# A change to a kernel

A Trainium2 kernel in Tile for eight cores. Each change is traced through the code before it is run; then its result is given, and at the end why.

## The inputs

From the reference program:

~~~python
kernel_name = 'mk_decoder_preln_d1_seqx_r4_a8357d'
~~~

The reference program's inputs, by name, type and shape, before any split over the cores:

~~~text
x: bfloat16 [32, 100, 256]
ctx_768: bfloat16 [32, 361, 192]
L0_attn_mu_x: bfloat16 [256]
L0_attn_W_x1: bfloat16 [160, 256]
L0_attn_W_x2: bfloat16 [256, 160]
L0_attn_x_bias: bfloat16 [5, 256]
L0_attn_W_r: bfloat16 [128, 256]
L0_attn_W_k: bfloat16 [128, 256]
L0_attn_W_v: bfloat16 [256, 256]
L0_attn_W_g: bfloat16 [256, 256]
L0_attn_A_w: bfloat16 [64, 256]
L0_attn_B_w: bfloat16 [128, 64]
L0_attn_b_w: bfloat16 [128]
L0_attn_bonus: bfloat16 [4, 32]
L0_attn_gn_weight: bfloat16 [256]
L0_attn_gn_bias: bfloat16 [256]
L0_attn_W_o: bfloat16 [256, 256]
L0_xattn_Wq: bfloat16 [256, 256]
L0_xattn_bq: bfloat16 [256]
L0_xattn_Wk: bfloat16 [192, 256]
L0_xattn_bk: bfloat16 [256]
L0_xattn_Wv: bfloat16 [192, 256]
L0_xattn_bv: bfloat16 [256]
L0_xattn_Wo: bfloat16 [256, 256]
L0_xattn_bo: bfloat16 [256]
L0_ffn_Wr: bfloat16 [8, 256]
L0_ffn_W1: bfloat16 [8, 1024, 256]
L0_ffn_W2: bfloat16 [8, 256, 512]
~~~

## The kernel

This version passes the check below. Parts that the changes do not touch are left out, as marked.

~~~python
import numpy as np
import ml_dtypes
import concourse.bass as bass
import concourse.tile as tile
from concourse import mybir
BF = mybir.dt.bfloat16
F32 = mybir.dt.float32
U16 = mybir.dt.uint16
ALU = mybir.AluOpType
ACT = mybir.ActivationFunctionType
AX = mybir.AxisListType
NB, T, D = 4, 100, 256
NT = NB * T
NKV = 361
KT = [(0, 128), (128, 128), (256, 105)]
LV = [128, 64, 32, 16, 8, 4]
def input_shard_spec():
    ax = ("core_a", "core_b", "hbm")
    return {"x": (ax, None, None), "ctx_768": (ax, None, None)}
def _decay_matrix():
    m = np.zeros((128, len(LV) * T), np.float32)
    for l, blk in enumerate(LV):
        c = blk // 2
        for t in range(T):
            mid = (t // blk) * blk + c
            if t >= mid:
                m[mid:t, l * T + t] = -1.0
            else:
                m[t + 1:min(mid, T), l * T + t] = -1.0
    return m.astype(ml_dtypes.bfloat16)
def _masks():
    s = (np.arange(128) % 32)[:, None]
    t = np.arange(32)[None, :]
    out = []
    for blk in (16, 8, 4):
        c = blk // 2
        out.append((s // blk == t // blk) & (s % blk < c) & (t % blk >= c))
    out.append((s // 2 == t // 2) & (s <= t))
    m = np.stack(out, 1)
    return m.reshape(128, 4 * 32)
# ... lines 41 to 71 left out
class VT:
    n = 0
    def __init__(self, pool, shape, dt, name, tag, bufs, psum):
        self.pool, self.shape, self.dt, self.name, self.tag, self.bufs, self.psum = pool, list(shape), dt, name, tag, bufs, psum
        self.F = int(np.prod(shape[1:]))
        self.idx = np.arange(shape[0] * self.F, dtype=np.int32).reshape(shape)
        self.acc, self.real, self.ops, self.live = [], None, [], False
        VT.n += 1
        self.order = VT.n
    def __getitem__(self, k):
        return FA(self, [], self.idx, self.dt)[k]
    def get(self):
        if self.real is None:
            self.real = self.pool.tile(self.shape, self.dt, name=self.name, tag=self.tag, bufs=self.bufs)
        return self.real
class FA:
    def __init__(self, vt, chain, idx, dt):
        self.vt, self.chain, self.idx, self.dt = vt, chain, idx, dt
    @property
    def shape(self):
        return self.idx.shape
    def _mk(self, c, idx, dt=None):
        return FA(self.vt, self.chain + [c], idx, dt or self.dt)
    def __getitem__(self, k):
        return self._mk(lambda a: a[k], self.idx[k])
    def rearrange(self, p, **kw):
        return self._mk(lambda a: a.rearrange(p, **kw), _rearr(self.idx, p, kw))
    def unsqueeze(self, d):
        return self._mk(lambda a: a.unsqueeze(d), np.expand_dims(self.idx, d))
    def broadcast_to(self, s):
        return self._mk(lambda a: a.broadcast_to(s), np.broadcast_to(self.idx, s))
    def bitcast(self, dt):
        return self._mk(lambda a: a.bitcast(dt), self.idx, dt)
    def get(self):
        a = self.vt.get()
        for c in self.chain:
            a = c(a)
        return a
    def region(self):
        v, F = self.idx, self.vt.F
        p0, p1 = int(v.flat[0]) // F, int(v[-1].flat[0]) // F
        m = np.zeros(F, bool)
        m[v[0].ravel() % F] = True
        return p0, p1, int.from_bytes(np.packbits(m).tobytes(), "big")
    def free(self):
        return int(np.prod(self.idx.shape[1:]))
class Pool_:
    def __init__(self, pool, bufs, psum=False):
        self.pool, self.bufs, self.psum = pool, bufs, psum
    def tile(self, shape, dt, name=None, tag=None, bufs=None):
        return VT(self.pool, shape, dt, name, tag or name, bufs or self.bufs, self.psum)
class Op:
    pass
class Rec:
    def __init__(self, tc, handles):
        self.dummy, self.fill0, self.slack, self.thr, self.extra, self.pace = None, 1000.0, 100.0, 3400.0, 2, 4200.0
        self.tc, self.ops, self.last, self.brk, self.bias, self.stage, self.handles = tc, [], None, False, 0, "", handles
    def eng(self, key, flex=False):
        return _Eng(self, key, self.handles[key], flex)
    def affine(self, out, in_, scale, bias):
        n = out.free()
        v = sum(isinstance(q, FA) for q in (scale, bias))
        def fn(use):
            sc, bi = _g(scale), _g(bias)
            if use == "S":
                self.handles["S"].activation(out.get(), in_.get(), ACT.Identity, scale=sc, bias=bi)
            elif isinstance(scale, FA):
                self.handles["V"].tensor_scalar(out=out.get(), in0=in_.get(), scalar1=sc, scalar2=bi, op0=ALU.mult, op1=ALU.add)
            else:
                self.handles["V"].tensor_scalar(out=out.get(), in0=in_.get(), scalar1=bi, scalar2=None, op0=ALU.add)
        alts = {"V": 66.0 + n / (0.96 if in_.dt == F32 else 1.92) + 62.0 * v, "S": 51.0 + n / 1.2 + 93.0 * v}
        self.add("V", fn, [in_] + [q for q in (scale, bias) if isinstance(q, FA)], [out], alts["V"], 120.0, alts=alts)
    def copy(self, out, in_):
        n = out.free()
        def fn(use):
            if use == "S":
                self.handles["S"].copy(out=out.get(), in_=in_.get())
            else:
                self.handles["V"].tensor_copy(out=out.get(), in_=in_.get())
        self.add("V", fn, [in_], [out], 66.0 + n / 0.96, 110.0, alts={"V": 66.0 + n / (0.96 if in_.dt == F32 else 1.92), "S": 51.0 + n / 1.2})
    def collective(self, every, mine, cost=5000.0):
        def fn(use):
            ev, mg = every[:].get(), mine.get()
            with self.tc.collective(replica_groups=[list(range(8))], shared_outs=[ev], sems=1) as cc:
                (recv,) = cc.sems
                cc.remote_dma_broadcast_einops(ev, mg, remote_sem=recv, repeat="R p f -> S p R f")
                cc.wait_inc(recv, 16, acquire=[ev])
        self.add("G", fn, [mine], [every[:]], cost, 300.0)
    def add(self, key, fn, reads, writes, cost, lat, dma=False, tab=None, alts=None, w=0.0, cfg=None):
# ... lines 161 to 163 left out
        if o is None:
            o = Op()
            o.key, o.fns, o.cost, o.lat, o.deps, o.tab, o.alts, o.tiles, o.n = key, [], 0.0, lat, set(), tab, alts, set(), len(self.ops)
            o.w, o.fill, o.ftile, o.cfg0, o.cfg = 0.0, 0, None, cfg, cfg
            o.bias, o.done, o.dma, o.stage = self.bias, None, dma, self.stage
            self.ops.append(o)
        self.last, self.brk = o, False
        o.fns.append(fn)
# ... lines 172 to 174 left out
        for isw, lst in ((False, reads), (True, writes)):
            for a in lst:
# ... lines 177 to 181 left out
                t.acc.append((o, isw, p0, p1, m))
                if o not in t.ops:
                    t.ops.append(o)
                o.tiles.add(t)
        return o
    def split(self):
        self.brk = True
    def run(self, seed=0):
        order = self.schedule(seed)
        self.emit(order)
    def schedule(self, seed, gap=60.0):
        ops = self.ops
        rng = np.random.default_rng(seed)
        names = sorted({o.stage for o in ops})
        off = dict(zip(names, rng.normal(0.0, 3000.0 if seed else 0.0, len(names))))
        jit = rng.normal(0.0, 300.0 if seed else 0.0, len(ops))
        for o in ops:
            o.fill, o.ftile, o.pri = 0, None, o.bias + off[o.stage] + jit[o.n]
            for t in o.tiles:
                t.live, t.end, t.leng, t.lend = False, 0.0, None, 0.0
        succ = {o: [] for o in ops}
        for o in ops:
            for d in o.deps:
                succ[d].append(o)
        for o in reversed(ops):
            o.lvl = o.cost + o.lat + max([s.lvl for s in succ[o]], default=0.0)
        nd = {o: len(o.deps) for o in ops}
        ready = {o: 0.0 for o in ops}
        avail = [o for o in ops if nd[o] == 0]
        free = {}
        tabs = "exp"
        lastcfg = None
        cols, PH, TK = {}, 8650.0, 3413.0
        tick = lambda t: int((t + PH) // TK)
        def rate(t):
            k = tick(t)
            if cols.get(k - 1, 0) < self.thr:
                return 1.62
            return 1.0 if cols.get(k - 2, 0) >= self.thr else 0.82
        def count(s, c, w):
            for k in range(tick(s), tick(s + c) + 1):
                a, b = k * TK - PH, (k + 1) * TK - PH
                cols[k] = cols.get(k, 0) + w * max(0.0, min(b, s + c) - max(a, s)) / max(c, 1.0)
        rem = {}
        for o in ops:
            for t in o.tiles:
                rem[t] = rem.get(t, 0) + 1
        pend = {}
        order = []
# ... lines 231 to 333 left out
    def restart(self):
        self.ops, self.last = [], None
    def in_order(self):
        with self.tc.nc.allow_low_precision(reason="bf16 operands of the next matmul"):
            for o in self.ops:
                for f in o.fns:
                    f(o.key)
    def emit(self, order):
        with self.tc.nc.allow_low_precision(reason="bf16 operands of the next matmul"), self.tc.manual_schedule():
            for o in order:
                for _ in range(o.fill):
                    d = self.dummy.get()
                    if o.ftile.dt == F32:
                        self.handles["PE"].matmul(o.ftile.get()[:, 0:256], d[:, 0:128], d[:, :].unsqueeze(1).broadcast_to([128, 2, 128]), start=True, stop=True)
                    else:
                        self.handles["PE"].transpose(o.ftile.get()[:, 0:128], d[:, 0:128], d[:, 0:128])
                for f in o.fns:
                    f(o.use)
    def slot_key(self, t):
        return t.tag
    def reserve(self, k):
        return 2 if k == "p1" else 0
def _g(a):
    return a.get() if isinstance(a, FA) else a
class _Eng:
    def __init__(self, rec, key, handle, flex=False):
        self.rec, self.key, self.h, self.flex = rec, key, handle, flex
    def __getattr__(self, name):
        def call(*args, **kw):
            return self.rec_op(name, args, kw)
        return call
    def rec_op(self, name, args, kw):
        pos = list(args)
        W, R = [], []
# ... lines 368 to 381 left out
        ps = any(a.vt.psum for a in W + R)
# ... lines 383 to 390 left out
        elif key == "PE":
# ... lines 392 to 396 left out
            if "tile_position" in kw:
# ... lines 398 to 400 left out
            K = pos[1].shape[0]
            up = lambda v: 32 if v <= 32 else (64 if v <= 64 else 128)
            cfg = (up(K), up(pos[1].free()))
            w = n * K / 128 * (0.25 if "tile_position" in kw and W[0].shape[0] <= 32 else 1.0)
# ... lines 405 to 424 left out
        def fn(use):
            getattr(self.rec.handles[use], name)(*[_g(a) for a in pos], **{k: _g(a) for k, a in kw.items()})
        if self.flex:
            alts = {"V": cost, "G": 184.0 + n * 1.8}
        return self.rec.add(key, fn, R, W, cost, lat, dma=dma, tab=tab, alts=alts, w=w, cfg=cfg)
def kernel(tc, ins, outs):
    nc = tc.nc
    out = outs[0]
    rec = Rec(tc, {"V": nc.vector, "S": nc.scalar, "G": nc.gpsimd, "PE": nc.tensor, "SP": nc.sync})
    V, S, G, PE, SY = (rec.eng(k) for k in ("V", "S", "G", "PE", "SP"))
    cp = lambda out, in_: rec.copy(out, in_)
    VG = rec.eng("V", flex=True)
    XG = (V, VG)
    JB = 3000
    NL = len(LV) * T
    eye = np.eye(128, dtype=np.float32)
    hm = np.zeros((128, 2), np.float32)
    hm[:, 0] = ((np.arange(128) // 16) % 2 == 0) * 0.25
    hm[:, 1] = ((np.arange(128) // 16) % 2 == 1) * 0.25
    CC = 128 + 128 + 2 + NL + 16
    one_d = nc.inline_tensor(np.ones((1, NB * NKV), np.float32).astype(ml_dtypes.bfloat16), name="c_one")
    const_d = nc.inline_tensor(np.concatenate([eye, _masks().astype(np.float32), hm, _decay_matrix().astype(np.float32),
                                           np.eye(4, dtype=np.float32).reshape(1, 16).repeat(128, 0)], 1)
                               .astype(ml_dtypes.bfloat16), name="c_all")
    with tc.tile_pool(name="w", bufs=1) as wp_, tc.tile_pool(name="a", bufs=1) as aa_, \
            tc.tile_pool(name="r", bufs=2) as rp_, \
            tc.tile_pool(name="ps", bufs=8, space=bass.MemoryType.PSUM) as pp_:
        wp, ap_, rp, pp = Pool_(wp_, 1), Pool_(aa_, 1), Pool_(rp_, 2), Pool_(pp_, 8, True)
        def ps(dt=F32, name="pt"):
            return pp.tile([128, 512 if dt == F32 else 1024], dt, tag="p1", name=name)
        mul = lambda o, a, b: V.tensor_tensor(out=o, in0=a, in1=b, op=ALU.mult)
        dum = wp.tile([128, 128], BF, name="dum")
        V.memset(dum[:], 0.0)
        rec.dummy = dum
        mhalf = wp.tile([T, 8], F32, name="mhalf")
        V.memset(mhalf[:], -0.5)
        x_sb = wp.tile([T, NB, D], BF, name="x_sb")
        xv = ins["x"].rearrange("b t c -> t b c")
        cst = wp.tile([128, CC], BF, name="cst")
        vrow = wp.tile([32, 128], BF, name="vrow")
        V.memset(vrow[:], 0.0)
        wx2n = wp.tile([128, 2, 160], BF, name="wx2n")
        bwn = wp.tile([128, 64], BF, name="bwn")
        bwT = wp.tile([65, 128], BF, name="bwT")
        ctx_n = wp.tile([128, NB, 3, 192], BF, name="ctx_n")
        wk1 = wp.tile([96, D], BF, name="wk1")
        wk2 = wp.tile([97, D], BF, name="wk2")
        wv1 = wp.tile([96, D], BF, name="wv1")
        wv2 = wp.tile([97, D], BF, name="wv2")
        wq = wp.tile([128, 2, D], BF, name="wq")
        wo = wp.tile([128, 2, D], BF, name="wo")
        bo = wp.tile([T, D], BF, name="bo")
        wrn = wp.tile([8, D], BF, name="wrn")
        ident = cst[:, 0:128]
        maskb = cst[:, 128:256].rearrange("p (l t) -> p l t", l=4)
        maski = maskb.bitcast(U16)
        decay = cst[:, 258:258 + NL]
        r2 = lambda k: ins[k].rearrange("(k p) -> k p", p=128)
        row = lambda k: ins[k].rearrange("(o c) -> o c", o=1)
        def tload(name, rows, cols, src=None):
            t = wp.tile([128, cols // 128, rows], BF, name="T" + name)
            SY.dma_start_transpose(out=t[:], in_=ins[name][:, :] if src is None else src)
            return t
        if True:
            SY.dma_start(out=x_sb[:], in_=xv)
            wx1T = tload("L0_attn_W_x1", 160, 256)
            wx2T = tload("L0_attn_W_x2", 256, 128, src=ins["L0_attn_W_x2"][:, 0:128])
            awT = tload("L0_attn_A_w", 64, 256)
            wrT = tload("L0_attn_W_r", 128, 256)
            wkT = tload("L0_attn_W_k", 128, 256)
            wvT = tload("L0_attn_W_v", 256, 256)
            wgT = tload("L0_attn_W_g", 256, 256)
            woT = tload("L0_attn_W_o", 256, 256)
# ... lines 498 to 502 left out
            for e in range(8):
                t1 = wp.tile([128, 2, 1024], BF, name="W1T%d" % e)
                SY.dma_start_transpose(out=t1[:], in_=ins["L0_ffn_W1"][e])
                W1T.append(t1)
                t2 = wp.tile([128, 4, 256], BF, name="W2T%d" % e)
                SY.dma_start_transpose(out=t2[:], in_=ins["L0_ffn_W2"][e])
                W2T.append(t2)
        S.dma_start(out=cst[:], in_=const_d[:, :])
        S.dma_start(out=wx2n[:], in_=ins["L0_attn_W_x2"].rearrange("(k p) c -> p k c", p=128))
        S.dma_start(out=bwn[:], in_=ins["L0_attn_B_w"][:, :])
        for i in range(2):
            S.dma_start(out=ctx_n[:, :, i, :], in_=ins["ctx_768"][:, i * 128:(i + 1) * 128, :].rearrange("b p c -> p b c"))
        xT = wp.tile([128, 2, NB, T + 1], BF, name="xT")
        V.memset(xT[:, :, :, 0:1], 0.0)
        KQ = wp.tile([128, 2, 2, 7, 2, 128], BF, name="KQ")
        ind = wp.tile([128, 4, 32], BF, name="ind")
        V.tensor_copy(out=ind[:].rearrange("p c (a b) -> p c a b", b=4),
                      in_=cst[:, 858:874].rearrange("p (c b) -> p c b", b=4).unsqueeze(2).broadcast_to([128, 4, 8, 4]))
        SB = wp.tile([128, 4, 128], BF, name="SB")
        for c in range(4):
            G.tensor_copy(out=SB[:, c].rearrange("p (g r) -> p g r", r=32),
                          in_=cst[:, 0:128].rearrange("p (g r) -> p g r", r=32)[:, :, c:c + 1].broadcast_to([128, 4, 32]))
        ctxT1 = wp.tile([96, NB, NKV], BF, name="ctxT1")
        ctxT2 = wp.tile([97, NB, NKV], BF, name="ctxT2")
        SY.dma_start(out=ctxT2[96:97, :, :].rearrange("p b k -> p (b k)"), in_=one_d[:, :])
        wt = wp.tile([65, NT], BF, name="wt")
        SY.dma_start(out=wt[64:65, :], in_=one_d[:, 0:NT])
        mine = wp.tile([128, NB * D], BF, name="mine")
        def ln_stats(src, g):
            st = rp.tile([T, 2, 6], F32, name="st")
            mv = rp.tile([T, 2, 2], F32, name="mv")
            rs = rp.tile([T, 2], F32, name="rs")
            for j in range(2):
                V.bn_stats(out=st[:, j, :], in_=src[:, 2 * g + j, :])
                V.bn_aggr(out=mv[:, j, :], in_=st[:, j, :])
            V.tensor_scalar(out=rs[:], in0=mv[:, :, 1], scalar1=1e-5, scalar2=None, op0=ALU.add)
            G.tensor_tensor(out=rs[:], in0=rs[:], in1=mhalf[:, 0:2], op=ALU.pow)
            return mv, rs
        def ln_T(src, g, dst, off, mv, rs, tagn):
            xn = rp.tile([T, 2, D], BF, name="xn")
            for j in range(2):
                V.tensor_scalar(out=xn[:, j, :], in0=src[:, 2 * g + j, :], scalar1=mv[:, j, 0:1], scalar2=rs[:, j:j + 1],
                                op0=ALU.subtract, op1=ALU.mult)
            pt = ps(BF)
            for k in range(2):
                for j in range(2):
                    c = (2 * k + j) * T
                    PE.transpose(pt[:, c:c + T], xn[:, j, k * 128:(k + 1) * 128], ident[0:T, 0:T])
            cp(out=dst[:, :, 2 * g:2 * g + 2, off:off + T], in_=pt[:, 0:4 * T].rearrange("p (k b t) -> p k b t", k=2, b=2))
        st1 = []
        if True:
            G.dma_start(out=vrow[0:2, :], in_=r2("L0_attn_mu_x"))
            G.dma_start(out=vrow[2:12, :], in_=ins["L0_attn_x_bias"].rearrange("n (k p) -> (n k) p", p=128))
            st1.append(ln_stats(x_sb, 0))
            G.dma_start(out=vrow[12:13, :], in_=ins["L0_attn_bonus"].rearrange("(o h) k -> o (h k)", o=1))
            G.dma_start(out=vrow[13:15, :], in_=r2("L0_attn_gn_weight"))
            G.dma_start(out=vrow[15:17, :], in_=r2("L0_attn_gn_bias"))
            G.dma_start(out=vrow[17:19, :], in_=r2("L0_xattn_bq"))
            G.dma_start(out=bwT[64:65, :], in_=row("L0_attn_b_w"))
            st1.append(ln_stats(x_sb, 1))
            G.dma_start(out=ctx_n[0:105, :, 2, :], in_=ins["ctx_768"][:, 256:361, :].rearrange("b p c -> p b c"))
            for w1_, w2_, n, bn in ((wk1, wk2, "L0_xattn_Wk", "L0_xattn_bk"), (wv1, wv2, "L0_xattn_Wv", "L0_xattn_bv")):
                G.dma_start(out=w1_[:], in_=ins[n][0:96, :])
                G.dma_start(out=w2_[0:96, :], in_=ins[n][96:192, :])
                G.dma_start(out=w2_[96:97, :], in_=row(bn))
            for g in range(2):
                G.memset(KQ[:, g, 0, 0, :, 64:T], 0.0)
                G.memset(KQ[:, g, 1, 0, :, 0:64], 0.0)
                G.memset(KQ[:, g, :, 2, :, 0:96], 0.0)
                G.memset(KQ[:, g, 1, 3:7, :, T:128], 0.0)
            G.memset(mine[96:128, :], 0.0)
        ln_T(x_sb, 0, xT, 1, *st1[0], "1")
        vec = wp.tile([128, 32], F32, name="vec")
        hmask = wp.tile([128, 2], F32, name="hmask")
        gnh = wp.tile([128, 4], F32, name="gnh")
        wx2Tb = wp.tile([32, 256], BF, name="wx2Tb")
        wrt = wp.tile([128, 2, 8], BF, name="wrt")
        pv = ps(BF)
        PE.transpose(pv[:, 0:32], vrow[:, :], ident[0:32, 0:32])
        cp(out=vec[:], in_=pv[:, 0:32])
        pw = ps(BF)
        for k in range(2):
            PE.transpose(pw[0:32, k * 128:(k + 1) * 128], wx2n[:, k, 128:160], ident)
        PE.transpose(pw[0:64, 256:384], bwn[:, :], ident)
        cp(out=wx2Tb[:], in_=pw[0:32, 0:256])
        cp(out=bwT[0:64, :], in_=pw[0:64, 256:384])
        V.tensor_copy(out=hmask[:], in_=cst[:, 256:258])
        V.tensor_scalar(out=gnh[:], in0=vec[:, 13:17], scalar1=0.5, scalar2=None, op0=ALU.mult)
        bqm = wp.tile([128, 2, 2], F32, name="bqm")
        V.tensor_tensor(out=bqm[:], in0=vec[:, 17:19].unsqueeze(2).broadcast_to([128, 2, 2]), in1=hmask[:].unsqueeze(1).broadcast_to([128, 2, 2]), op=ALU.mult)
        wmu = wp.tile([128, 2, 160], BF, name="wmu")
        wmm = wp.tile([128, 2, 160], BF, name="wmm")
        for k in range(2):
            V.tensor_scalar(out=wmu[:, k, :], in0=wx1T[:, k, :], scalar1=vec[:, k:k + 1], scalar2=None, op0=ALU.mult)
        V.tensor_tensor(out=wmm[:], in0=wx1T[:], in1=wmu[:], op=ALU.subtract)
        vs = wp.tile([128, 2, 4], F32, name="vs")
        wvc = wp.tile([128, 2, 256], BF, name="wvc")
        A = ap_.tile([T, 4, NB, T], BF, name="A")
        x1 = ap_.tile([T, NB, D], F32, name="x1")
        x1b = ap_.tile([T, NB, D], F32, name="x1b")
        h4 = lambda a: a.rearrange("p k (h v) -> p k h v", h=4)
        def phase1(g):
            KS, QS = KQ[:, g, 0], KQ[:, g, 1]
            b0 = 2 * g
            x0 = lambda k: xT[:, k, b0:b0 + 2, 1:T + 1]
            xs_ = lambda k: xT[:, k, b0:b0 + 2, 0:T]
            v3 = lambda a: a.rearrange("p (b t) -> p b t", b=2)
            delta = rp.tile([128, 2, 200], BF, name="delta")
            V.tensor_tensor(out=delta[:].rearrange("p k (b t) -> p k b t", b=2), in0=xT[:, :, b0:b0 + 2, 0:T],
                            in1=xT[:, :, b0:b0 + 2, 1:T + 1], op=ALU.subtract)
            zp = ps()
            for j, (c0, cn) in enumerate(((0, 128), (128, 32))):
                n = 0
                for k in range(2):
# ... lines 617 to 619 left out
            z0 = rp.tile([128, 200], BF, name="z0")
            z1 = rp.tile([32, 200], BF, name="z1")
# ... lines 622 to 624 left out
            def mixed(n):
# ... lines 626 to 632 left out
                t = rp.tile([128, 2, 200], BF, name="dm%d" % n)
# ... lines 634 to 637 left out
                else:
                    for m in range(2):
                        V.scalar_tensor_tensor(out=t[:, m, :], in0=mp[:, m * 200:m * 200 + 200], scalar=vec[:, 2 + 2 * n + m:3 + 2 * n + m],
                                               in1=delta[:, m, :], op0=ALU.add, op1=ALU.mult)
                VG.tensor_tensor(out=t[:].rearrange("p k (b t) -> p k b t", b=2), in0=t[:].rearrange("p k (b t) -> p k b t", b=2),
                                 in1=xT[:, :, b0:b0 + 2, 1:T + 1], op=ALU.add)
                dm[n] = t
            def proj_T(outp, wT, n, c0, cn):
                for k in range(2):
                    PE.matmul(outp, wT[:, k, c0:c0 + cn], dm[n][:, k, :], start=(k == 0), stop=(k == 1))
# ... lines 648 to 656 left out
            w_sb = rp.tile([T, 2, 128], BF, name="w_sb")
            S.activation(w_sb[:].rearrange("p b k -> p (b k)"), lw[0:T, 0:256], ACT.Exp)
            rk = ps()
            proj_T(rk[:, 0:200], wrT, 0, 0, 128)
            proj_T(rk[:, 200:400], wkT, 2, 0, 128)
            E = rp.tile([128, 6, 2, T], BF, name="E")
            for jl in range(2):
                for j in range(2):
                    ep = ps()
                    PE.matmul(ep[:, 0:300], w_sb[:, j, :], decay[0:T, jl * 300:(jl + 1) * 300], start=True, stop=True)
                    S.activation(E[:, 3 * jl:3 * jl + 3, j, :], ep[:, 0:300].rearrange("p (l t) -> p l t", l=3), ACT.Exp)
            qk = rp.tile([128, 2, 2, T], BF, name="qk")
            cp(out=qk[:].rearrange("p a b t -> p (a b t)"), in_=rk[:, 0:400])
            q_bf, k_bf = qk[:, 0], qk[:, 1]
            u = vec[:, 12:13]
            VG.tensor_scalar(out=QS[:, 6, :, 0:T:2], in0=q_bf[:, :, 0:T:2], scalar1=u, scalar2=None, op0=ALU.mult)
            VG.tensor_copy(out=QS[:, 6, :, 1:T:2], in_=q_bf[:, :, 1:T:2])
            VG.tensor_scalar(out=KS[:, 6, :, 1:T:2], in0=k_bf[:, :, 1:T:2], scalar1=u, scalar2=None, op0=ALU.mult)
            VG.tensor_copy(out=KS[:, 6, :, 0:T:2], in_=k_bf[:, :, 0:T:2])
            for l, lo, w in ((0, 64, 36), (1, 32, 32), (1, 96, 4)):
                mul(QS[:, l, :, lo:lo + w], q_bf[:, :, lo:lo + w], E[:, l, :, lo:lo + w])
            for l, lo, w in ((0, 0, 64), (1, 0, 32), (1, 64, 32)):
                mul(KS[:, l, :, lo:lo + w], k_bf[:, :, lo:lo + w], E[:, l, :, lo:lo + w])
            g32 = lambda a, o: a[:, :, 0:96].rearrange("p b (n s) -> p b n s", s=32)[:, :, :, o:o + 16]
            mul(g32(QS[:, 2], 16), g32(q_bf, 16), g32(E[:, 2], 16))
            mul(g32(KS[:, 2], 0), g32(k_bf, 0), g32(E[:, 2], 0))
            bc = lambda a: a.unsqueeze(1).broadcast_to([128, 3, 2, T])
            mul(QS[:, 3:6, :, 0:T], bc(q_bf), E[:, 3:6])
            mul(KS[:, 3:6, :, 0:T], bc(k_bf), E[:, 3:6])
            mixed(3)
            if g == 0:
                V.tensor_reduce(out=vs[:], in_=h4(wvT[:]), axis=AX.X, op=ALU.add)
                V.tensor_scalar(out=vs[:], in0=vs[:], scalar1=1.0 / 64, scalar2=None, op0=ALU.mult)
                V.tensor_tensor(out=h4(wvc[:]), in0=h4(wvT[:]), in1=vs[:].unsqueeze(3).broadcast_to([128, 2, 4, 64]), op=ALU.subtract)
            vp = ps()
            for j in range(2):
                for k in range(2):
                    PE.matmul(vp[0:T, j * 256:(j + 1) * 256], dm[3][:, k, j * T:(j + 1) * T], wvc[:, k, :], start=(k == 0), stop=(k == 1))
            v_sb = rp.tile([T, 2, D], BF, name="v_sb")
            cp(out=v_sb[:].rearrange("p b c -> p (b c)"), in_=vp[0:T, :])
            mixed(4)
            gp = ps()
            for m in range(2):
                proj_T(gp[:, m * 200:m * 200 + 200], wgT, 4, m * 128, 128)
            sg = rp.tile([128, 400], BF, name="sg")
            th = rp.tile([128, 400], BF, name="th")
            S.activation(th[:], gp[:, 0:400], ACT.Tanh, scale=0.5)
            V.scalar_tensor_tensor(out=sg[:], in0=th[:], scalar=1.0, in1=gp[:, 0:400], op0=ALU.add, op1=ALU.mult)
            on = rp.tile([T, 2, D], BF, name="on")
            pts = [ps() for h in range(4)]
            hs = lambda h: slice(32 * h, 32 * h + 32)
            for j in range(2):
                for h in range(4):
                    PE.matmul(pts[h][0:T, j * T:(j + 1) * T], KS[hs(h), 0, j, 0:T], QS[hs(h), 0, j, 0:T],
                              start=(j == 0), stop=False, tile_position=(32 * h, 0), skip_group_check=True)
            for j in range(2):
                for r, c, w in ((0, 32, 32), (64, 96, 4)):
                    for h in range(4):
                        PE.matmul(pts[h][r:r + 32, j * T + c:j * T + c + w], KS[hs(h), 1, j, r:r + 32], QS[hs(h), 1, j, c:c + w],
                                  start=False, stop=False, tile_position=(32 * h, r), skip_group_check=True)
                for i in range(3):
                    for h in range(4):
# ... lines 719 to 729 left out
            Dg = rp.tile([128, 4, 2, 32], BF, name="Dg")
# ... lines 731 to 749 left out
            sq = rp.tile([T, 512], BF, name="sq", bufs=1)
            S.activation(sq[:], op_[0:T, :], ACT.Square)
            var = rp.tile([T, 8], F32, name="var")
# ... lines 753 to 762 left out
            ao = rp.tile([128, 2, 200], BF, name="ao")
# ... lines 764 to 773 left out
        kT = ap_.tile([128, 2, NB, NKV], BF, name="kT")
        v2 = ap_.tile([128, NB, 3, D], BF, name="v2")
# ... lines 776 to 797 left out
        woj = wp.tile([128, 2, 2, D], BF, name="woj")
        def wo_prep():
            for m in range(2):
                for j in range(2):
                    VG.tensor_scalar(out=woj[:, m, j, :], in0=wo[:, m, :], scalar1=hmask[:, j:j + 1], scalar2=4.0, op0=ALU.mult, op1=ALU.mult)
            pr = ps(BF)
            for k in range(2):
                PE.transpose(pr[:, 8 * k:8 * k + 8], wrn[:, k * 128:(k + 1) * 128], ident[0:8, 0:8])
            cp(out=wrt[:].rearrange("p a b -> p (a b)"), in_=pr[:, 0:16])
        x2T = ap_.tile([128, 2, NB, T], BF, name="x2T")
        x2 = x1b
        Rall = wp.tile([128, NB, T], BF, name="Rall")
        Q2s = {}
        def phase2(g):
            mv, rs = ln_stats(x1, g)
            ln_T(x1, g, x2T, 0, mv, rs, "2")
            Q2 = rp.tile([128, 2, 2, 200], BF, name="Q2")
            Q2s[g] = Q2
            qp = ps()
            for m in range(2):
# ... lines 818 to 820 left out
                for j in range(2):
                    rec.affine(Q2[:, m, j, :], qp[:, m * 200:m * 200 + 200], hmask[:, j:j + 1], bqm[:, m, j:j + 1])
            steps = [(j, i) for j in range(2) for i in range(3)]
            Ps, avs = {}, {}
            def scores(j, i):
                b = 2 * g + j
                o, n = KT[i]
                P = rp.tile([128, 4, 2, 200], BF, name="P", bufs=3)
                Ps[j, i] = P
                for g0 in (0, 2):
                    scs = {gi: ps() for gi in (g0, g0 + 1)}
                    rec.split()
                    for m in range(2):
                        for gi in (g0, g0 + 1):
                            PE.matmul(scs[gi][0:n, m * 200:(m + 1) * 200], kT[32 * gi:32 * gi + 32, m, b, o:o + n],
                                      Q2[32 * gi:32 * gi + 32, m, :, j * T:(j + 1) * T], start=True, stop=True, tile_position=(32 * gi, 0), conc=2)
                    for gi in (g0, g0 + 1):
                        S.activation(P[0:n, gi].rearrange("p m c -> p (m c)"), scs[gi][0:n, 0:400], ACT.Exp)
            def pv_(j, i):
                b = 2 * g + j
                o, n = KT[i]
                if i == 0:
                    avs[j] = (ps(), ps())
                av, sm = avs[j]
                rec.split()
                P = Ps.pop((j, i))
                for m in range(2):
                    for gi in range(4):
                        PE.matmul(av[32 * gi:32 * gi + 32, m * 200:(m + 1) * 200], v2[0:n, b, i, 128 * m + 32 * gi:128 * m + 32 * gi + 32],
                                  P[0:n, gi, m, :], start=(i == 0 and m == 0), stop=(i == 2), tile_position=(0, 32 * gi), skip_group_check=True)
                for q in range(4):
                    for gi in range(4):
                        PE.matmul(sm[32 * gi:32 * gi + 32, 0:T], ind[0:n, q, :], P[0:n, gi, q // 2, (q % 2) * T:(q % 2 + 1) * T],
                                  start=(i == 0 and q == 0), stop=(i == 2 and q == 3), tile_position=(0, 32 * gi), skip_group_check=True)
                if i == 2:
                    R = Rall[:, b, :]
                    V.reciprocal(out=R, in_=sm[:, 0:T])
                    rb = ps()
                    for c in range(4):
                        PE.matmul(rb[:, c * T:c * T + T], SB[:, c, :], R, start=True, stop=True)
                    avs_ = rp.tile([128, 400], BF, name="avs")
                    cp(avs_[:], av[:, 0:400])
                    TT = rp.tile([128, 2, 2, T], BF, name="TT")
                    mul(TT[:].rearrange("p m j t -> p (m j t)"), rb[:, 0:400], avs_[:])
                    yp = ps()
                    n_ = 0
                    for m in range(2):
                        for jj in range(2):
                            PE.matmul(yp[0:T, 0:256], TT[:, m, jj, :], woj[:, m, jj, :], start=(n_ == 0), stop=(n_ == 3))
                            n_ += 1
                    V.tensor_tensor(out=x2[:, b, :], in0=yp[0:T, 0:256], in1=x1b[:, b, :], op=ALU.add)
            base = rec.bias
            for n_, st_ in enumerate(steps):
                rec.bias = base + JB * st_[0]
                scores(*st_)
                if n_ > 0:
                    rec.bias = base + JB * steps[n_ - 1][0]
                    pv_(*steps[n_ - 1])
            pv_(*steps[-1])
        x3T = ap_.tile([128, 2, NB, T], BF, name="x3T")
        everys = [wp.tile([128, 8, 2 * D], BF, name="every0", tag="KQ"), ap_.tile([128, 8, D], BF, name="every1"), ap_.tile([128, 8, D], BF, name="every2")]
        ov = out.rearrange("(r b) t c -> t r b c", r=8)
        def phase3(b, via_tanh):
            st = rp.tile([T, 6], F32, name="st3")
            mv = rp.tile([T, 2], F32, name="mv3")
            rs = rp.tile([T, 1], F32, name="rs3")
            V.bn_stats(out=st[:], in_=x2[:, b, :])
            V.bn_aggr(out=mv[:], in_=st[:])
            V.tensor_scalar(out=rs[:], in0=mv[:, 1:2], scalar1=1e-5, scalar2=None, op0=ALU.add)
            G.tensor_tensor(out=rs[:], in0=rs[:], in1=mhalf[:, 0:1], op=ALU.pow)
            xn = rp.tile([T, D], BF, name="xn3")
            V.tensor_scalar(out=xn[:], in0=x2[:, b, :], scalar1=mv[:, 0:1], scalar2=rs[:, 0:1], op0=ALU.subtract, op1=ALU.mult)
            xf = rp.tile([T, D], F32, name="xf", bufs=1)
            VG.tensor_scalar(out=xf[:], in0=x2[:, b, :], scalar1=mv[:, 0:1], scalar2=rs[:, 0:1], op0=ALU.subtract, op1=ALU.mult)
            xl = rp.tile([T, D], BF, name="xl", bufs=1)
            VG.tensor_tensor(out=xl[:], in0=xf[:], in1=xn[:], op=ALU.subtract)
            pt = ps(BF)
            for k in range(2):
                PE.transpose(pt[:, k * T:k * T + T], xn[:, k * 128:(k + 1) * 128], ident[0:T, 0:T])
            cp(out=x3T[:, :, b, :], in_=pt[:, 0:2 * T].rearrange("p (k t) -> p k t", k=2))
            rec.split()
            pl = ps(BF)
            for k in range(2):
                PE.transpose(pl[:, k * T:k * T + T], xl[:, k * 128:(k + 1) * 128], ident[0:T, 0:T])
            x3l = rp.tile([128, 2, T], BF, name="x3l", bufs=1)
            cp(out=x3l[:], in_=pl[:, 0:2 * T].rearrange("p (k t) -> p k t", k=2))
            lp = ps()
            for k in range(4):
                PE.matmul(lp[0:T, 0:8], x3T[:, k, b, :] if k < 2 else x3l[:, k - 2, :], wrt[:, k % 2, :], start=(k == 0), stop=(k == 3))
            lg = rp.tile([T, 8], F32, name="lg")
            cp(out=lg[:], in_=lp[0:T, 0:8])
            mx = rp.tile([T, 8], F32, name="mx")
            V.max(out=mx[:], in_=lg[:])
            ms = rp.tile([T, 1], F32, name="ms")
            V.tensor_scalar(out=ms[:], in0=mx[:, 0:1], scalar1=mx[:, 1:2], scalar2=-0.5, op0=ALU.add, op1=ALU.mult)
            ex = rp.tile([T, 8], F32, name="ex")
            S.activation(ex[:], lg[:], ACT.Tanh, bias=ms[:, 0:1])
            ge = rp.tile([T, 8], F32, name="ge")
            V.tensor_scalar(out=ge[:], in0=lg[:], scalar1=mx[:, 1:2], scalar2=0.25 if via_tanh else 0.5, op0=ALU.is_ge, op1=ALU.mult)
            gt = rp.tile([T, 8], BF, name="gt")
            V.scalar_tensor_tensor(out=gt[:], in0=ex[:], scalar=1.0, in1=ge[:], op0=ALU.add, op1=ALU.mult)
            GB = rp.tile([128, 8, T], BF, name="GB", bufs=2)
            for e2 in range(2):
# ... lines 924 to 927 left out
            xgs = [rp.tile([128, 2, T], BF, name="xg", bufs=6) for e in range(8)]
# ... lines 929 to 931 left out
            for e in range(8):
                at = rp.tile([128, 4, T], BF, name="at", bufs=3)
# ... lines 934 to 942 left out
                if via_tanh:
                    si = rp.tile([128, 400], F32, name="si", bufs=3)
                    S.activation(si[:], hg[:, 0:400], ACT.Tanh, scale=0.5)
                    V.scalar_tensor_tensor(out=si[:], in0=si[:], scalar=1.0, in1=hg[:, 0:400], op0=ALU.add, op1=ALU.mult)
                else:
                    si = rp.tile([128, 400], BF, name="sj", tag="si", bufs=3)
# ... lines 949 to 954 left out
            yT = rp.tile([128, 2, T], BF, name="yT")
# ... lines 956 to 971 left out
        fl = wp.tile([128, 8], BF, name="fl")
        efl = wp.tile([128, 8, 8], BF, name="efl")
        one1 = wp.tile([128, 1], BF, name="one1")
        G.memset(one1[:], 1.0)
        bad = wp.tile([1, 1], mybir.dt.int32, name="bad")
        def check():
            okr = rp.tile([128, 1], F32, name="okr")
            okt = rp.tile([128, NT], BF, name="okt", tag="E")
# ... lines 980 to 987 left out
            fm = rp.tile([1, 1], F32, name="fm")
            V.tensor_reduce(out=fm[:], in_=fs[0:1, 0:64], axis=AX.X, op=ALU.min)
            V.tensor_scalar(out=bad[:], in0=fm[:], scalar1=127.5, scalar2=None, op0=ALU.is_lt)
        def safe_attention(b):
            g, j = b // 2, b % 2
            G.tensor_tensor(out=x2[:, b, :], in0=x1[:, b, :], in1=bo[:], op=ALU.add)
            y = rp.tile([T, D], BF, name="ys", tag="on")
            for h in range(16):
# ... lines 996 to 999 left out
                s1 = rp.tile([T, NKV], F32, name="s1", tag="E")
                V.tensor_scalar(out=s1[:], in0=sc[0:T, 0:NKV], scalar1=10000.0, scalar2=-10000.0, op0=ALU.min, op1=ALU.max)
                nm = rp.tile([T, 2], F32, name="nm", tag="lg")
                V.tensor_reduce(out=nm[:, 0:1], in_=s1[:], axis=AX.X, op=ALU.max)
                V.tensor_scalar(out=nm[:, 0:1], in0=nm[:, 0:1], scalar1=-1.0, scalar2=None, op0=ALU.mult)
                p = rp.tile([T, NKV], BF, name="pn", tag="P", bufs=3)
# ... lines 1006 to 1011 left out
                pT = rp.tile([128, 3, T], BF, name="pT", tag="P", bufs=3)
                V.tensor_copy(out=pT[:, 0:2, :].rearrange("p a t -> p (a t)"), in_=tp[:, 0:2 * T])
                V.tensor_copy(out=pT[0:105, 2, :], in_=tp[0:105, 2 * T:3 * T])
                op = ps()
                for i, (o, n) in enumerate(KT):
                    PE.matmul(op[0:T, 0:16], pT[0:n, i, :], v2[0:n, b, i, 16 * h:16 * h + 16], start=(i == 0), stop=(i == 2))
                V.tensor_scalar(out=y[:, 16 * h:16 * h + 16], in0=op[0:T, 0:16], scalar1=nm[:, 1:2], scalar2=None, op0=ALU.mult)
            tp = ps(BF)
            for m in range(2):
                PE.transpose(tp[:, m * T:m * T + T], y[:, m * 128:(m + 1) * 128], ident[0:T, 0:T])
            yT = rp.tile([128, 2, T], BF, name="yTs", tag="ao")
            V.tensor_copy(out=yT[:].rearrange("p m t -> p (m t)"), in_=tp[:, 0:2 * T])
            xp = ps()
            for m in range(2):
                PE.matmul(xp[0:T, 0:D], yT[:, m, :], wo[:, m, :], start=(m == 0), stop=(m == 1))
            V.tensor_tensor(out=x2[:, b, :], in0=xp[0:T, 0:D], in1=x2[:, b, :], op=ALU.add)
        def stage(name, bias, *fs):
            rec.stage, rec.bias = name, bias
            rec.split()
            for f, a in fs:
                f(*a)
# ... lines 1033 to 1035 left out
        stage("kvb", 12000, (kvprep, (2,)), (kvprep, (3,)))
        stage("P2a", 0, (phase2, (0,)))
        stage("P2b", 12000, (phase2, (1,)))
        stage("ck", 20000, (check, ()))
        for b in range(4):
            stage("M%d" % b, 4000 * b, (phase3, (b, b < 2)))
        rec.run(218)
        redo = nc.values_load(bad[0:1, 0:1].get(), min_val=0, max_val=1)
        with tc.If(redo > 0, preferred_fallthrough_block=False):
            rec.restart()
            for b in range(4):
                safe_attention(b)
                phase3(b, False)
            rec.in_order()
~~~

## The check

Each version is built for the chip and then run in the instruction-level simulator with its race detector on. The run must end, and the outputs must be finite and agree with the reference within bounds. A version can fail by a data race, a semaphore race, a deadlock, NaN or inf, wrong values, a read of memory that it has not written, or a refusal by the build. The simulator fills memory that was never written with NaN and refuses most reads of bytes that still belong to an earlier tile. Tile gives a tile its slot at its first write; tiles of one tag take their slots in the order in which the code first writes them, while other ready work may be reordered; a deadlock over slots is found when the kernel is built.

## Change 1, to the kernel above

~~~diff
--- before.py
+++ after.py
@@ -452,7 +452,7 @@
         wp, ap_, rp, pp = Pool_(wp_, 1), Pool_(aa_, 1), Pool_(rp_, 2), Pool_(pp_, 8, True)
         def ps(dt=F32, name="pt"):
             return pp.tile([128, 512 if dt == F32 else 1024], dt, tag="p1", name=name)
-        mul = lambda o, a, b: V.tensor_tensor(out=o, in0=a, in1=b, op=ALU.mult)
+        mul = lambda o, a, b: VG.tensor_tensor(out=o, in0=a, in1=b, op=ALU.mult)
         dum = wp.tile([128, 128], BF, name="dum")
         V.memset(dum[:], 0.0)
         rec.dummy = dum
@@ -541,7 +541,7 @@
         def ln_T(src, g, dst, off, mv, rs, tagn):
             xn = rp.tile([T, 2, D], BF, name="xn")
             for j in range(2):
-                V.tensor_scalar(out=xn[:, j, :], in0=src[:, 2 * g + j, :], scalar1=mv[:, j, 0:1], scalar2=rs[:, j:j + 1],
+                VG.tensor_scalar(out=xn[:, j, :], in0=src[:, 2 * g + j, :], scalar1=mv[:, j, 0:1], scalar2=rs[:, j:j + 1],
                                 op0=ALU.subtract, op1=ALU.mult)
             pt = ps(BF)
             for k in range(2):
@@ -687,7 +687,7 @@
             if g == 0:
                 V.tensor_reduce(out=vs[:], in_=h4(wvT[:]), axis=AX.X, op=ALU.add)
                 V.tensor_scalar(out=vs[:], in0=vs[:], scalar1=1.0 / 64, scalar2=None, op0=ALU.mult)
-                V.tensor_tensor(out=h4(wvc[:]), in0=h4(wvT[:]), in1=vs[:].unsqueeze(3).broadcast_to([128, 2, 4, 64]), op=ALU.subtract)
+                VG.tensor_tensor(out=h4(wvc[:]), in0=h4(wvT[:]), in1=vs[:].unsqueeze(3).broadcast_to([128, 2, 4, 64]), op=ALU.subtract)
             vp = ps()
             for j in range(2):
                 for k in range(2):
@@ -827,15 +827,14 @@
                 o, n = KT[i]
                 P = rp.tile([128, 4, 2, 200], BF, name="P", bufs=3)
                 Ps[j, i] = P
-                for g0 in (0, 2):
-                    scs = {gi: ps() for gi in (g0, g0 + 1)}
+                for m in range(2):
+                    scs = [ps(), ps()]
                     rec.split()
-                    for m in range(2):
-                        for gi in (g0, g0 + 1):
-                            PE.matmul(scs[gi][0:n, m * 200:(m + 1) * 200], kT[32 * gi:32 * gi + 32, m, b, o:o + n],
-                                      Q2[32 * gi:32 * gi + 32, m, :, j * T:(j + 1) * T], start=True, stop=True, tile_position=(32 * gi, 0), conc=2)
-                    for gi in (g0, g0 + 1):
-                        S.activation(P[0:n, gi].rearrange("p m c -> p (m c)"), scs[gi][0:n, 0:400], ACT.Exp)
+                    for gi in range(4):
+                        PE.matmul(scs[gi // 2][0:n, (gi % 2) * 200:(gi % 2 + 1) * 200], kT[32 * gi:32 * gi + 32, m, b, o:o + n],
+                                  Q2[32 * gi:32 * gi + 32, m, :, j * T:(j + 1) * T], start=True, stop=True, tile_position=(32 * gi, 0), conc=4)
+                    for g2 in range(2):
+                        S.activation(P[0:n, 2 * g2:2 * g2 + 2, m, :], scs[g2][0:n, 0:400].rearrange("p (g c) -> p g c", g=2), ACT.Exp)
             def pv_(j, i):
                 b = 2 * g + j
                 o, n = KT[i]
@@ -861,7 +860,7 @@
                     avs_ = rp.tile([128, 400], BF, name="avs")
                     cp(avs_[:], av[:, 0:400])
                     TT = rp.tile([128, 2, 2, T], BF, name="TT")
-                    mul(TT[:].rearrange("p m j t -> p (m j t)"), rb[:, 0:400], avs_[:])
+                    V.tensor_tensor(out=TT[:].rearrange("p m j t -> p (m j t)"), in0=rb[:, 0:400], in1=avs_[:], op=ALU.mult)
                     yp = ps()
                     n_ = 0
                     for m in range(2):
@@ -889,7 +888,7 @@
             V.tensor_scalar(out=rs[:], in0=mv[:, 1:2], scalar1=1e-5, scalar2=None, op0=ALU.add)
             G.tensor_tensor(out=rs[:], in0=rs[:], in1=mhalf[:, 0:1], op=ALU.pow)
             xn = rp.tile([T, D], BF, name="xn3")
-            V.tensor_scalar(out=xn[:], in0=x2[:, b, :], scalar1=mv[:, 0:1], scalar2=rs[:, 0:1], op0=ALU.subtract, op1=ALU.mult)
+            VG.tensor_scalar(out=xn[:], in0=x2[:, b, :], scalar1=mv[:, 0:1], scalar2=rs[:, 0:1], op0=ALU.subtract, op1=ALU.mult)
             xf = rp.tile([T, D], F32, name="xf", bufs=1)
             VG.tensor_scalar(out=xf[:], in0=x2[:, b, :], scalar1=mv[:, 0:1], scalar2=rs[:, 0:1], op0=ALU.subtract, op1=ALU.mult)
             xl = rp.tile([T, D], BF, name="xl", bufs=1)
@@ -1039,7 +1038,7 @@
         stage("ck", 20000, (check, ()))
         for b in range(4):
             stage("M%d" % b, 4000 * b, (phase3, (b, b < 2)))
-        rec.run(218)
+        rec.run(306)
         redo = nc.values_load(bad[0:1, 0:1].get(), min_val=0, max_val=1)
         with tc.If(redo > 0, preferred_fallthrough_block=False):
             rec.restart()
~~~

### Trace

1. Hunks in order.
 - `mul` goes from `V` to `VG`: the products into `QS`/`KS` (tile `KQ`) and every other caller of `mul`.
 - `ln_T`: the two writes of `xn[:, j, :]` become `VG`; tag `xn`, shape [100, 2, 256].
 - `wvc`: its subtract becomes `VG`; `wvT`, `vs`, `wvc`.
 - `scores`: the loop over pairs of heads `g0` becomes a loop over `m`; two tiles of tag `p1` per trip; four row tiles write two banks; `conc=4`; the Exp writes `P[0:n, 2g2:2g2+2, m, :]`.
 - `TT`: `mul` is replaced by an explicit `V.tensor_tensor`; reads `rb` in PSUM.
 - `phase3` `xn`: `V` becomes `VG`; tag `xn3`.
 - `rec.run(306)`: the seed of the recorder's order.

2. `mul` on `VG`. `VG = rec.eng("V", flex=True)` gives `alts = {"V": cost, "G": ...}`, so an operation may land on GpSimd. Could a PSUM operand get there? The Trainium skill (PSUM) says GpSimd cannot touch PSUM. The printed callers of `mul` take `QS`, `KS`, `q_bf`, `k_bf`, `E`: all from `rp` or `wp`, in SBUF. `q_bf` is `qk[:, 0]`, filled by `cp(out=qk..., in_=rk[:, 0:400])`, so the PSUM read stays in `cp`. The one printed caller with a PSUM input, `TT`, is given back to `V` by a later hunk. Other callers could sit in omitted parts of phase1; they are not shown.

3. Are the products still ordered against their neighbours? `G.memset(KQ[:, g, 0, 0, :, 64:T], 0.0)` and the products write parts of one tile. The recorder notes each access through `region()`, and Tile sets its semaphores from the engine finally named in `getattr(self.rec.handles[use], name)`. Moving an operation to `G` therefore moves its waits with it. The product shapes such as `[128, 3, 2, T]` with `unsqueeze(1).broadcast_to` agree on both sides as before.

4. `ln_T` `xn`. Inputs are `src` (`x_sb` or `x1`, SBUF), `mv[:, j, 0:1]` and `rs[:, j:j + 1]`, both F32 [T,1]. `xf` already has a `VG.tensor_scalar` of the same two scalars and operators. `rs` comes from `G.tensor_tensor(... op=ALU.pow)` before it. The readers are the PE transposes of `xn`, which Tile makes wait. Closed by the operand memory: nothing here is PSUM.

5. `wvc`. `wvT` is bf16 in SBUF; `vs` is F32 [128, 2, 4], broadcast to [128, 2, 4, 64]; the output view `h4(wvc[:])` has the same shape. Three free dimensions remain per operand. `vs` is written by the two lines above on `V`. The later matmul reads `wvc[:, k, :]` after this write is recorded. No fault found.

6. `scores`, shapes first. For g=0, j=0, i=0: `o, n = 0, 128`. At m=0, gi=0 the moving operand `Q2[0:32, 0, :, 0:100]` is 2 x 100 = 200 columns; the output is `scs[0][0:128, 0:200]`. gi=1 writes `scs[0][0:128, 200:400]`, gi=2 `scs[1][0:128, 0:200]`, gi=3 `scs[1][0:128, 200:400]`. A row of 400 F32 is 1600 bytes, within a 2048-byte bank.

7. Does the Exp gather the right heads? `scs[g2][0:n, 0:400].rearrange("p (g c) -> p g c", g=2)` puts columns 0-199 at head 2*g2 and 200-399 at head 2*g2+1, matching `P[0:n, 2 * g2:2 * g2 + 2, m, :]`, [n, 2, 200]. Over m = 0, 1 and g2 = 0, 1 all four heads and both m are written before `pv_` reads `P[0:n, gi, m, :]`. On the last trip, i=2, n=105 on both sides. Values are placed correctly.

8. Slots. Before, each trip over `g0` had two `p1` tiles, four per call; after, each trip over `m` has two, again four. The tag's 8 slots see the same demand. Whether seed 306 finds an order depends on omitted lines of `schedule`; nothing printed suggests it cannot.

9. Accumulate bits. gi=1 with `start=True` clears the whole bank's bits, which include gi=0's columns. Is gi=0's sum lost? Each group is a single matmul, `start=True, stop=True`, and only bits are cleared, not data. No later matmul adds to it, so the clear is harmless.

10. Bank sharing in time. The matmuls carry `tile_position=(32 * gi, 0)`: gi=0 is row tile 0 and gi=1 is row tile 32. Both outputs lie in `scs[0]`, one bank, partitions 0 to n-1, so the same quadrants. In the old code `scs[gi]` gave each row tile its own bank; only the two `m` of one row tile shared a bank.

11. Does anything hold gi=1 until gi=0 is done? The Trainium skill (TensorE) says matmuls in distinct row groups run concurrently, starting about 4 ns apart, while 200 columns need at least 83 ns at 2.4 GHz. The Trainium skill (PSUM) says different row tiles cannot access one bank at the same time, that software must synchronise them, and that such a pair raises the collision. Column offsets 0 and 200 do not help, since the rule is by bank and quadrant.

12. Could Tile's dependencies separate them? Both instructions are on TensorE, and their columns are disjoint, so no data dependency asks for a wait; two TensorE instructions get queue order only, which does not cover row tiles. `rec.split()` is called before the four, not between them. `conc=4` goes into omitted lines of rec_op; the name speaks of concurrency, and no printed line makes a wait of it. The matmuls are issued in order gi=0, 1, 2, 3, so 0 and 1 are neighbours, and so are 2 and 3. Step 9's harmless clear does not remove this conflict.

13. `TT`. `in0=rb[:, 0:400]` is PSUM, `in1=avs_[:]` SBUF bf16: one PSUM tensor input on VectorE, allowed. `V` is not flex, so GpSimd cannot take it.

14. `phase3` `xn`: `x2` is SBUF, scalars [T,1] F32, the same form as `xf` just below. `safe_attention`'s fallback runs it through `f(o.key)`, key "V". No fault.

15. Seed: it changes `off` and `jit` in `schedule`; dependencies in `o.deps` do not depend on it.

16. Weighing: the engine moves and shapes hold. The new sharing of one bank by row tiles 0/32 and 64/96 is met at the first `scores` call, and every later one repeats it, whatever the schedule. Values placed as in step 7 would be right if the writes were serial. The forecast is an unordered PSUM bank conflict; the remaining doubt is how strictly the detector treats two TensorE row tiles.

Verdict before the run: it fails with a data race (chance of passing: 24 in 100).

### Result

The version failed with a data race.

~~~text
concourse.bass_interp.WorkerRaceCondition: Worker process crashed during simulation: 1 (exit code 1), 2 (exit code 1), 3 (exit code 1), 4 (exit code 1), 5 (exit code 1), 6 (exit code 1), 7 (exit code 1), 8 (exit code 1)
Worker 1 raised bass_rust.PsumBankConflict: PSUM bank conflict (core 0): PE WRITE(pt_1170) and the earlier PE WRITE(pt_1170) both use PSUM bank 2, partitions 0-31, and nothing orders them: the earlier instruction is PE instruction #1216 and engine PE is only synchronized with PE instructions through #1194. PSUM collision: two Tensor Engine matmuls from different row tiles (stationary operands at SBUF partitions 0 and 32, tiling mode 32x128) write the same PSUM bank quadrant (partitions 0-127 and 0-127) without ordering. The PE array runs different row tiles of one tiling mode concurrently; on  [cut]
Prior Instruction I-1181 :  PE Matmult wait:S[Activation_88]>=73 out=[dt.float32@pt_1170_set:[[512, 128], [1, 200]]] in=[dt.bfloat16@Q2_1161_set+400:[[800, 32], [200, 2], [1, 100]], dt.bfloat16@kT_482_set+1444:[[2888, 32], [1, 128]]] start_tensor_calc=True stop_tensor_calc=True tile_size=(32, 128) tile_position=(0, 0) ldweights=False  layer=timed_kernel
Current Instruction I-1182 :  PE Matmult out=[dt.float32@pt_1170_set+200:[[512, 128], [1, 200]]] in=[dt.bfloat16@Q2_1161_set+26000:[[800, 32], [200, 2], [1, 100]], dt.bfloat16@kT_482_set+93860:[[2888, 32], [1, 128]]] start_tensor_calc=True stop_tensor_calc=True tile_size=(32, 128) tile_position=(32, 0) ldweights=False  update:S[PE_88]+=12 layer=timed_kernel
Prior Instruction Traceback:
File "kernel.py", line 1041, in kernel
rec.run(306)
File "kernel.py", line 191, in run
self.emit(order)
File "kernel.py", line 351, in emit
f(o.use)
~~~

## Trying a fix

Steps 10 to 12 found this fault: instructions I-1181 (row tile 0) and I-1182 (row tile 32, column offset 200) both write pt_1170 in PSUM bank 2, with PE synchronised only through #1194. A repair must supply a bank for each of the four row tiles.

~~~diff
--- before.py
+++ after.py
@@ -828,12 +828,12 @@
                 P = rp.tile([128, 4, 2, 200], BF, name="P", bufs=3)
                 Ps[j, i] = P
+                scs = [ps() for gi in range(4)]
+                rec.split()
                 for m in range(2):
-                    scs = [ps(), ps()]
-                    rec.split()
                     for gi in range(4):
-                        PE.matmul(scs[gi // 2][0:n, (gi % 2) * 200:(gi % 2 + 1) * 200], kT[32 * gi:32 * gi + 32, m, b, o:o + n],
+                        PE.matmul(scs[gi][0:n, m * 200:(m + 1) * 200], kT[32 * gi:32 * gi + 32, m, b, o:o + n],
                                   Q2[32 * gi:32 * gi + 32, m, :, j * T:(j + 1) * T], start=True, stop=True, tile_position=(32 * gi, 0), conc=4)
-                    for g2 in range(2):
-                        S.activation(P[0:n, 2 * g2:2 * g2 + 2, m, :], scs[g2][0:n, 0:400].rearrange("p (g c) -> p g c", g=2), ACT.Exp)
+                for gi in range(4):
+                    S.activation(P[0:n, gi].rearrange("p m c -> p (m c)"), scs[gi][0:n, 0:400], ACT.Exp)
             def pv_(j, i):
                 b = 2 * g + j
~~~

Of the row-tiled matmuls of a call, each bank now receives only the two of one row tile, m = 0 and 1, which queue order covers, and the four heads stay neighbours with conc=4. Each Exp fills both m of its head. Four tiles per call remain, but all four are live together, beside the pair av, sm and the tiles of other stages, out of 8 slots. Phase1 already takes four through pts. The main risk is that schedule, partly left out, finds no order under reserve. Chance of passing: 66 in 100.

The patched version passed the check.

The run confirms that one bank per row tile cures the fault and that eight slots suffice at seed 306; the patched version was not run on a chip. The run tested the `VG` moves only together, and does not show which ran on GpSimd. Given up are the Exp between the two `m` and the two-tile trips. "The four heads" and "both m of its head" are wrong: `gi` indexes 32 partitions, which for each `m` hold two heads of 16. "Must supply a bank for each of the four row tiles" is too strict: the rule asks for order, so row tiles may share a bank if a wait separates their writes.

## Why change 1 failed

The deciding rule is in the Trainium skill (PSUM): different row tiles may not write one bank quadrant at the same time, and software must order them. Before the change, the layout of one tile per `gi`, in pairs, protected these lines.

A chip would be harmed: the skill page measured error 1004 at four or more columns per matmul for such writes, and these have 200. This kernel on a chip was not run.

The trace in hindsight. Steps 10 to 12 decided it, and they hold. The message settles step 16's doubt: the detector does treat two TensorE row tiles strictly. It also settles step 12's doubt about `conc=4`, which created no ordering here.

Steps 1 and 7 call `gi` a head; it indexes a row tile of 32 partitions, which `hmask` splits into two heads of 16 for each `m`, but neither step's argument rests on the word. Step 6's 1600 bytes and step 11's 83 ns recount correctly.

Steps 2, 8 and 15 leaned on omitted lines of phase1 and `schedule`. The patched version passed with the `VG` moves and seed 306 in place, so an order exists even with four `p1` tiles live at once, and none of the moves failed in that order. Which of those operations the recorder gave to GpSimd is not shown.

To carry over. When row-tiled matmuls are regrouped to share PSUM tiles, list the row tile, tiling mode and bank quadrants of all matmuls that no wait separates, neighbours or not: disjoint columns and issue order do not separate two row tiles of one tiling mode in one bank quadrant.
